# A change to a kernel

A Trainium2 kernel in Tile. Each change is traced through the code before it is run; then its result is given, and at the end why.

## The reference

~~~python
import numpy as np
import jax
import jax.numpy as jnp
def _softmax(x, axis=-1):
    return jax.nn.softmax(x, axis=axis)
def _gelu(x):
    return jax.nn.gelu(x, approximate=True)
def _silu(x):
    return jax.nn.silu(x)
def _sigmoid(x):
    return jax.nn.sigmoid(x)
def _layernorm(x, axis=-1, eps=1e-05):
    m = jnp.mean(x, axis=axis, keepdims=True)
    v = jnp.var(x, axis=axis, keepdims=True)
    return (x - m) / jnp.sqrt(v + eps)
def _scatter_add(tgt, idx, src, axis=0):
    return tgt.at[idx].add(src)
def _segment_sum(src, seg, n):
    return jax.ops.segment_sum(src, seg, n)
kernel_name = 'mk_seq_postln_d1_jaxref_r4_92fd38'
def setup_inputs(seed: int=0):
    np.random.seed(seed)
    _w = jnp.asarray
    def _L0_attn_setup():
        import jax, jax.numpy as jnp
        import numpy as np
        EMBED_DIM = 256
        PROJ_DIM = 64
        key = jax.random.key(seed)
        kx, kq, kk = jax.random.split(key, 3)
        x = jax.random.normal(kx, (8, 1024, EMBED_DIM), dtype=jnp.float32)
        scale = 1.0 / PROJ_DIM ** 0.5
        q_proj = jax.random.normal(kq, (EMBED_DIM, PROJ_DIM), dtype=jnp.float32) * scale
        k_proj = jax.random.normal(kk, (EMBED_DIM, PROJ_DIM), dtype=jnp.float32) * scale
        return {'x': x, 'q_proj': q_proj, 'k_proj': k_proj}
    _L0_attn_in = _L0_attn_setup()
    def _L0_ffn_setup():
        import jax, jax.numpy as jnp
        import numpy as np
        B, S, D, H, E, F, K = (2, 256, 256, 16, 8, 1024, 2)
        EPS = 1e-05
        def _layernorm(x, g, b):
            mu = jnp.mean(x, axis=-1, keepdims=True)
            var = jnp.mean(jnp.square(x - mu), axis=-1, keepdims=True)
            return (x - mu) * jax.lax.rsqrt(var + EPS) * g + b
        key = jax.random.key(seed)
        ks = jax.random.split(key, 12)
        w = lambda k, shape: jax.random.normal(k, shape, dtype=jnp.float32) * 0.02
        return {'x': jax.random.normal(ks[0], (B, S, D), dtype=jnp.float32), 'ln1_g': jnp.ones((D,), jnp.float32), 'ln1_b': jnp.zeros((D,), jnp.float32), 'ln2_g': jnp.ones((D,), jnp.float32), 'ln2_b': jnp.zeros((D,), jnp.float32), 'Wq': w(ks[1], (D, D)), 'Wk': w(ks[2], (D, D)), 'Wv': w(ks[3], (D, D)), 'Wo': w(ks[4], (D, D)), 'Wg': w(ks[5], (D, E)), 'W1': w(ks[6], (E, D, F)), 'b1': jnp.zeros((E, F), jnp.float32), 'W2': w(ks[7], (E, F, D)), 'b2': jnp.zeros((E, D), jnp.float32)}
    _L0_ffn_in = _L0_ffn_setup()
    _d = {'L0_attn_x': _L0_attn_in['x'], 'L0_attn_q_proj': _L0_attn_in['q_proj'], 'L0_attn_k_proj': _L0_attn_in['k_proj'], 'L0_ffn_ln1_g': _L0_ffn_in['ln1_g'], 'L0_ffn_ln1_b': _L0_ffn_in['ln1_b'], 'L0_ffn_ln2_g': _L0_ffn_in['ln2_g'], 'L0_ffn_ln2_b': _L0_ffn_in['ln2_b'], 'L0_ffn_Wq': _L0_ffn_in['Wq'], 'L0_ffn_Wk': _L0_ffn_in['Wk'], 'L0_ffn_Wv': _L0_ffn_in['Wv'], 'L0_ffn_Wo': _L0_ffn_in['Wo'], 'L0_ffn_Wg': _L0_ffn_in['Wg'], 'L0_ffn_W1': _L0_ffn_in['W1'], 'L0_ffn_b1': _L0_ffn_in['b1'], 'L0_ffn_W2': _L0_ffn_in['W2'], 'L0_ffn_b2': _L0_ffn_in['b2']}
    _x0 = _d['L0_attn_x']
    _d['L0_attn_x'] = jax.random.normal(jax.random.fold_in(jax.random.key(seed), 1), (1, 4096, 256), dtype=_x0.dtype)
    del _x0
    return _d
def reference(L0_attn_x, L0_attn_q_proj, L0_attn_k_proj, L0_ffn_ln1_g, L0_ffn_ln1_b, L0_ffn_ln2_g, L0_ffn_ln2_b, L0_ffn_Wq, L0_ffn_Wk, L0_ffn_Wv, L0_ffn_Wo, L0_ffn_Wg, L0_ffn_W1, L0_ffn_b1, L0_ffn_W2, L0_ffn_b2):
    def _L0_attn_ref(x, q_proj, k_proj):
        import jax, jax.numpy as jnp
        import numpy as np
        EMBED_DIM = 256
        PROJ_DIM = 64
        q_prime = jnp.exp(jnp.einsum('bld,de->ble', x, q_proj))
        k_prime = jnp.exp(jnp.einsum('bld,de->ble', x, k_proj))
        kv = jnp.einsum('ble,bld->bed', k_prime, x)
        num = jnp.einsum('ble,bed->bld', q_prime, kv)
        z = 1.0 / (jnp.sum(q_prime, axis=-1, keepdims=True) + 1e-08)
        return num * z
    def _L0_ffn_ref(x, ln1_g, ln1_b, ln2_g, ln2_b, Wq, Wk, Wv, Wo, Wg, W1, b1, W2, b2):
        import jax, jax.numpy as jnp
        import numpy as np
        B, S, D, H, E, F, K = (2, 256, 256, 16, 8, 1024, 2)
        EPS = 1e-05
        def _layernorm(x, g, b):
            mu = jnp.mean(x, axis=-1, keepdims=True)
            var = jnp.mean(jnp.square(x - mu), axis=-1, keepdims=True)
            return (x - mu) * jax.lax.rsqrt(var + EPS) * g + b
        Bb, Ss, Dd = x.shape
        Dh = Dd // H
        h = _layernorm(x, ln1_g, ln1_b)
        q = (h @ Wq).reshape(Bb, Ss, H, Dh)
        k = (h @ Wk).reshape(Bb, Ss, H, Dh)
        v = (h @ Wv).reshape(Bb, Ss, H, Dh)
        scores = jnp.einsum('bqhd,bkhd->bhqk', q, k) / jnp.sqrt(jnp.float32(Dh))
        attn = jax.nn.softmax(scores, axis=-1)
        ctx = jnp.einsum('bhqk,bkhd->bqhd', attn, v).reshape(Bb, Ss, Dd)
        x = x + ctx @ Wo
        m = _layernorm(x, ln2_g, ln2_b)
        xt = m.reshape(-1, Dd)
        T = xt.shape[0]
        probs = jax.nn.softmax(xt @ Wg, axis=-1)
        wts, idx = jax.lax.top_k(probs, K)
        wts = wts / jnp.sum(wts, axis=-1, keepdims=True)
        h1 = jax.nn.gelu(jnp.einsum('td,edf->etf', xt, W1) + b1[:, None, :])
        ye = jnp.einsum('etf,efd->etd', h1, W2) + b2[:, None, :]
        sel = ye[idx, jnp.arange(T)[:, None], :]
        moe_out = jnp.sum(wts[..., None] * sel, axis=1).reshape(Bb, Ss, Dd)
        return x + moe_out
    x = L0_attn_x
    x = _layernorm(x + _L0_attn_ref(x, L0_attn_q_proj, L0_attn_k_proj), axis=-1)
    x = _layernorm(x + _L0_ffn_ref(x, L0_ffn_ln1_g, L0_ffn_ln1_b, L0_ffn_ln2_g, L0_ffn_ln2_b, L0_ffn_Wq, L0_ffn_Wk, L0_ffn_Wv, L0_ffn_Wo, L0_ffn_Wg, L0_ffn_W1, L0_ffn_b1, L0_ffn_W2, L0_ffn_b2), axis=-1)
    return x
_drawn_inputs = setup_inputs
def setup_inputs(seed=0):
    import zlib
    import numpy as np
    out = dict(_drawn_inputs(seed))
    spreads = {'L0_ffn_ln1_g': (1.0, 0.6),
     'L0_ffn_ln1_b': (0.0, 0.8),
     'L0_ffn_ln2_g': (1.0, 0.6),
     'L0_ffn_ln2_b': (0.0, 0.409),
     'L0_ffn_b1': (0.0, 0.618),
     'L0_ffn_b2': (0.0, 0.1)}
    factors = {'L0_ffn_Wq': 8.0, 'L0_ffn_Wk': 8.0}
    for name, (base, spread) in spreads.items():
        noise = np.random.default_rng([zlib.crc32(name.encode()), seed]).standard_normal(out[name].shape)
        drawn = base * np.exp(spread * noise) if base else spread * noise
        out[name] = jnp.asarray(drawn.astype(out[name].dtype))
    for name, factor in factors.items():
        out[name] = (out[name] * factor).astype(out[name].dtype)
    return out
~~~

## The kernel

This version passes the check below. Parts that the changes do not touch are left out, as marked.

~~~python
from collections import deque
from contextlib import ExitStack
import concourse.bass as bass
import concourse.tile as tile
from concourse import mybir
from concourse.bass import ds
from concourse.masks import make_identity
from concourse._compat import with_exitstack
F32 = mybir.dt.float32
F16 = mybir.dt.float16
I32 = mybir.dt.int32
U32 = mybir.dt.uint32
AF = mybir.ActivationFunctionType
ALU = mybir.AluOpType
AX = mybir.AxisListType
PSUM = bass.MemoryType.PSUM
DRAM = bass.MemoryType.DRAM
@with_exitstack
def kernel_body(
    ctx: ExitStack,
    tc: tile.TileContext,
    x: bass.AP,
    q_proj: bass.AP,
    k_proj: bass.AP,
    ln1_g: bass.AP,
    ln1_b: bass.AP,
    ln2_g: bass.AP,
    ln2_b: bass.AP,
    wq: bass.AP,
    wk: bass.AP,
    wv: bass.AP,
    wo: bass.AP,
    wg: bass.AP,
    w1: bass.AP,
    b1: bass.AP,
    w2: bass.AP,
    b2: bass.AP,
    out: bass.AP,
):
    nc = tc.nc
    P = 128
    N, D = x.shape
    NT = N // P
    CH = 512
    NC = N // CH
    TPC = CH // P
    H, DH = 16, 16
    NP = H // 2
    NG = 4
    E = wg.shape[1]
    F = w1.shape[2]
    FT = F // P
    KD = D // P
    LR = q_proj.shape[1]
    EPS = 1e-5
    MS = 32768.0
    VW = DH + 1
    BLK = 256
    NBLK = 2 * N // BLK + E - 1
    NEARLY = 6
    NLIST = E * N + BLK
    PAD_CODE = 4 * N - 1
    LEAD = 8
    NGRP = NC * NG
    dram = ctx.enter_context(tc.tile_pool(name="dram", bufs=1, space=DRAM))
    cp = ctx.enter_context(tc.tile_pool(name="cp", bufs=1))
    qh_d = dram.tile([2, P, N], F16, name="qh_d")
    ql_d = dram.tile([2, P, N], F16, name="ql_d")
    kh_d = dram.tile([2, P, N], F16, name="kh_d")
    kl_d = dram.tile([2, P, N], F16, name="kl_d")
    x2_d = dram.tile([N, D], F32, name="x2_d")
    list_d = dram.tile([NLIST, 1], I32, name="list_d")
    y_d = dram.tile([2 * N, D], F32, name="y_d")
    w1s_d = dram.tile([E, 2, P, KD, F], F16, name="w1s_d")
    w2s_d = dram.tile([E, 2, P, FT, D], F16, name="w2s_d")
    sc_d = dram.tile([E, P, KD + FT], F32, name="sc_d")
    ident = cp.tile([P, P], F32, name="ident")
    make_identity(nc, ident)
    ident16 = cp.tile([P, P], F16, name="ident16")
    nc.vector.tensor_copy(ident16, ident)
    ones = cp.tile([P, P], F32, name="ones")
    nc.vector.memset(ones, 1.0)
    tri = cp.tile([P, P], F32, name="tri")
    nc.gpsimd.affine_select(
        tri, ones, pattern=[[1, P]], compare_op=ALU.is_gt, fill=0.0, base=0, channel_multiplier=-1
    )
    mhalf = cp.tile([P, 8], F32, name="mhalf")
    nc.vector.memset(mhalf, -0.5)
    iota_i = cp.tile([P, E], I32, name="iota_i")
    nc.gpsimd.iota(iota_i, pattern=[[1, E]], base=0, channel_multiplier=0)
    iota8 = cp.tile([P, E], F32, name="iota8")
    nc.vector.tensor_copy(iota8, iota_i)
    iotap_i = cp.tile([P, 1], I32, name="iotap_i")
    nc.gpsimd.iota(iotap_i, pattern=[[1, 1]], base=0, channel_multiplier=1)
    iotap = cp.tile([P, 1], F32, name="iotap")
    nc.vector.tensor_copy(iotap, iotap_i)
    off = cp.tile([P, E], F32, name="off")
    nc.vector.tensor_scalar(off, iota8, float(N), None, ALU.mult)
    code = cp.tile([P, NT, 2], I32, name="code")
    nc.gpsimd.iota(code, pattern=[[2 * P, NT], [1, 2]], base=0, channel_multiplier=2)
    lnp = cp.tile([P, 4, KD], F32, name="lnp")
    wo_sb = cp.tile([P, KD, D], F32, name="wo_sb")
    wg_sb = cp.tile([P, KD, E], F32, name="wg_sb")
    wts = cp.tile([P, NT, 2], F32, name="wts")
    mainst = ExitStack()
    mp = mainst.enter_context(tc.tile_pool(name="mp", bufs=1))
    xs = cp.tile([P, NT, D], F32, name="xs")
    ks = mp.tile([P, NP, N], F16, name="ks")
    vs = mp.tile([P, NT, H * VW + 16], F32, name="vs")
    qsz = [mp.tile([P, 4, CH], F16, name=f"qsz{i}") for i in range(4)]
    for t in qsz:
        nc.gpsimd.memset(t, 0.0)
    nc.gpsimd.memset(vs, 1.0)
    czero = mp.tile([2, CH], F16, name="czero")
    nc.vector.memset(czero, 0.0)
    smp = mainst.enter_context(tc.tile_pool(name="smp", bufs=2))
    ps1st = ExitStack()
    def rstd(dst, var):
        n = var.shape[1]
        nc.vector.tensor_scalar(dst, var, EPS, None, ALU.add)
        nc.gpsimd.tensor_tensor(dst, dst, mhalf[:, :n], ALU.pow)
    def half_exponent(v, up, down):
        nc.vector.tensor_scalar(
            up.bitcast(I32), v.bitcast(I32), 1, 0x3F800000, ALU.logical_shift_right, ALU.bitwise_and
        )
        nc.vector.tensor_scalar(up.bitcast(I32), up.bitcast(I32), 64 << 23, None, ALU.add)
        nc.vector.tensor_scalar(down.bitcast(I32), up.bitcast(I32), -1, 254 << 23, ALU.mult, ALU.add)
    pha = ExitStack()
    wp = pha.enter_context(tc.tile_pool(name="wp", bufs=1))
    ckst = wp.tile([16, CH], F16, name="ckst")
# ... lines 131 to 133 left out
    qkp = wp.tile([P, KD, 2 * LR], F32, name="qkp")
    wq_sb = wp.tile([P, KD, D], F32, name="wq_sb")
    wk_sb = wp.tile([P, KD, D], F32, name="wk_sb")
    wv_sb = wp.tile([P, KD, D], F32, name="wv_sb")
# ... lines 138 to 154 left out
    qkT = wp.tile([P, N], F32, name="qkT")
    kv_sb = wp.tile([LR, D + 1], F32, name="kv_sb")
    nc.vector.memset(kv_sb[:, D : D + 1], 1.0)
    qscale = wp.tile([P, 2], F32, name="qscale")
    kscale = wp.tile([P, 2], F32, name="kscale")
    with tc.tile_pool(name="a1", bufs=2) as a1, tc.tile_pool(name="a1p", bufs=2, space=PSUM) as a1p:
        def balance():
            bnd = a1.tile([P, KD], F32, name="bnd", bufs=1)
            bnd2 = a1.tile([P, KD], F32, name="bnd2", bufs=1)
# ... lines 164 to 166 left out
            pb = a1p.tile([P, 4], F32, name="pb", bufs=1)
            for i, w in enumerate((wq_sb, wk_sb)):
                aw = a1.tile([P, KD, D], F32, name="aw", bufs=1)
# ... lines 170 to 177 left out
            bb = a1.tile([P, 4], F32, name="bb", bufs=1)
            nc.vector.tensor_scalar(bb, pb, 1e-18, 1e18, ALU.max, ALU.min)
            ratio = a1.tile([P, 2], F32, name="ratio", bufs=1)
# ... lines 181 to 184 left out
        pkv = a1p.tile([LR, D], F32, name="pkv", bufs=1)
        for c in range(NC):
            if c == NC - 2:
                balance()
            xT = a1.tile([P, KD, CH], F32, name="xT")
            for kt in range(KD):
                pt = a1p.tile([P, CH], F32, name="pt")
# ... lines 192 to 199 left out
            pq = a1p.tile([P, CH], F32, name="pq")
# ... lines 201 to 203 left out
            pk = a1p.tile([P, TPC, LR], F32, name="pk", bufs=1)
# ... lines 205 to 207 left out
            kpr = a1.tile([P, TPC, LR], F32, name="kpr")
# ... lines 209 to 215 left out
    stg = pha.enter_context(tc.tile_pool(name="stg", bufs=2))
    a2 = pha.enter_context(tc.tile_pool(name="a2", bufs=2))
    ps1 = ps1st.enter_context(tc.tile_pool(name="ps1", bufs=3, space=PSUM))
    a2pst = ExitStack()
    a2p = a2pst.enter_context(tc.tile_pool(name="a2p", bufs=1, space=PSUM))
    def load_q(G):
        qc, g = divmod(G, NG)
        dst = qsz[G % 4].rearrange("p (a b) n -> p a b n", b=2)
        for hd in range(2):
            for r0, src in ((0, qh_d), (16, ql_d), (32, qh_d)):
                nc.sync.dma_start(
                    dst[64 * hd + r0 : 64 * hd + r0 + 16, :, hd, :],
                    src[hd, 32 * g : 32 * g + 32, qc * CH : (qc + 1) * CH].rearrange(
                        "(p d) n -> d p n", d=DH
                    ),
                )
            nc.sync.dma_start(
                dst[64 * hd + 48 : 64 * hd + 50, :, hd, :],
                czero.unsqueeze(1).to_broadcast([2, 2, CH]),
            )
    mxs = {}
    def s1_tile(G, hq, kc):
        hl, qt = divmod(hq, TPC)
        if G not in mxs:
            mxs[G] = smp.tile([P, 16, 8], F32, name="mx")
        pr = 2 * (G % NG) + hl // 2
        s1 = ps1.tile([P, CH], F32, name="s1")
        nc.tensor.matmul(
            s1, qsz[G % 4][:, hl, qt * P : (qt + 1) * P], ks[:, pr, kc * CH : (kc + 1) * CH],
            start=True, stop=True,
        )
        nc.vector.tensor_reduce(mxs[G][:, hq, kc : kc + 1], s1, AX.X, ALU.max)
    fst = {}
    def front_a(c):
        xc = xs[:, c * TPC : (c + 1) * TPC, :]
        f = fst[c] = {
            "mv": a2.tile([P, 2, TPC, 2], F32, name="mv", bufs=3),
            "rs": a2.tile([P, 2, TPC], F32, name="rs", bufs=3),
            "nb": a2.tile([P, 2, TPC], F32, name="nb", bufs=3),
            "bs": a2.tile([P, 2, TPC, 6], F32, name="bs", bufs=3),
        }
        den = a2.tile([P, TPC], F32, name="den")
        for j2 in range(2):
            js = (2 * j2, 2 * j2 + 1)
            pns = []
            for j in js:
                t = c * TPC + j
                pn = a2p.tile([P, D + 1], F32, name="pn", bufs=2)
# ... lines 264 to 279 left out
    def norm(f, i, dst, src):
        rs, nb = f["rs"][:, i, :], f["nb"][:, i, :]
        nc.vector.scalar_tensor_tensor(nb, f["mv"][:, i, :, 0], -1.0, rs, ALU.mult, ALU.mult)
        for j in range(TPC):
            nc.scalar.activation(
                dst[:, j, :], src[:, j, :], AF.Identity, bias=nb[:, j : j + 1], scale=rs[:, j : j + 1]
            )
    def front_b(c):
# ... lines 288 to 297 left out
        f["xh"] = a2.tile([P, TPC, D], F32, name="xh")
        norm(f, 1, f["xh"], xc)
        yield
    def front_t(c):
        xh = fst.pop(c)["xh"]
        hT = a2.tile([P, KD, CH], F32, name="hT")
        hTs[c] = hT
        for kt in range(KD):
            pt = a2p.tile([P, CH], F32, name="pp", bufs=3)
            for j in range(TPC):
                nc.tensor.transpose(pt[:, j * P : (j + 1) * P], xh[:, j, kt * P : (kt + 1) * P], ident)
            nc.scalar.activation(
                hT[:, kt, :], pt, AF.Identity, bias=lnp[:, 1, kt : kt + 1], scale=lnp[:, 0, kt : kt + 1]
            )
        yield
    def back(c):
        hT = hTs.pop(c)
        for w, scale, hi_d, lo_d in ((wk_sb, kscale, kh_d, kl_d), (wq_sb, qscale, qh_d, ql_d)):
            for hd in range(2):
                ps = a2p.tile([P, CH], F32, name="pp", bufs=3)
# ... lines 318 to 322 left out
                hi = stg.tile([P, CH], F16, name="hi")
                lo = stg.tile([P, CH], F16, name="lo")
                full = stg.tile([P, CH], F32, name="full")
# ... lines 326 to 342 left out
        for i in range(2):
            pv = a2p.tile([P, 2, D], F32, name="pp", bufs=3)
# ... lines 345 to 357 left out
    NS1 = NGRP * 32 * 4
    att = ExitStack()
    with tc.manual_schedule():
        def emit_s1(i):
            G, r = divmod(i, 128)
            kc, hq = divmod(r, 16)
            s1_tile(G, hq, kc)
        def m_gen(G):
            mx = mxs.pop(G)
            mm = smp.tile([P, 2 * TPC, 2], F32, name="mm")
# ... lines 368 to 372 left out
            pk = smp.tile([P, 2 * TPC, 2, 2], F16, name="pkm")
            res = smp.tile([P, 2 * TPC, 2], F32, name="resm")
# ... lines 375 to 383 left out
                )
            st = smp.tile([8, CH], F16, name="mst")
            nc.scalar.copy(st, pm[:8, :CH])
            msc = dram.tile([8, CH], F16, name="msc", bufs=2)
            nc.sync.dma_start(msc, st)
            dst = qsz[G % 4].rearrange("p (a b) n -> p a b n", b=2)
            for hd in range(2):
                nc.sync.dma_start(
                    dst[64 * hd + 48 : 64 * hd + 50, :, hd, :],
                    msc[4 * hd : 4 * hd + 4, :].rearrange("(r a) n -> r a n", r=2),
                )
        cur = [0]
        stores = []
        pace = [2]
        def misc():
            return banks[((cur[0] - 2) // 32 + 1) % 2]
        mgens = []
        chain = deque()
        def run_fill():
            for g in list(mgens):
                if next(g, 1):
                    mgens.remove(g)
            while chain and cur[0] % pace[0] == 0:
                if next(chain[0], 1):
                    chain.popleft()
                    continue
                break
        s1i = 128
        for i in range(NC + 3):
            gen = {
                "A": front_a(i) if i < NC else iter(()),
                "B": front_b(i - 1) if 1 <= i <= NC else iter(()),
                "T": front_t(i - 2) if 2 <= i < NC + 2 else iter(()),
                "K": back(i - 2) if 2 <= i < NC + 2 else iter(()),
            }
            s1q = deque((hq, i - 3) for hq in range(16)) if i >= 3 else deque()
            for n, step in enumerate("TABKAKBAKKBKK"):
                next(gen[step], None)
                for _ in range(1 + (n in (0, 5, 9))):
                    if s1q:
                        s1_tile(0, *s1q.popleft())
            while s1q:
                s1_tile(0, *s1q.popleft())
            if 5 <= i < NC + 2:
                for _ in range(4):
                    emit_s1(s1i)
                    s1i += 1
        a2pst.close()
        psb = att.enter_context(tc.tile_pool(name="psb", bufs=1, space=PSUM))
        banks = [psb.tile([P, CH], F32, name=f"bank{i}") for i in range(2)]
        ps2 = att.enter_context(tc.tile_pool(name="ps2", bufs=3, space=PSUM))
        mgens.append(m_gen(0))
        while s1i < 128 + 4 * LEAD:
            for _ in range(4):
                emit_s1(s1i)
                s1i += 1
            run_fill()
        pha.close()
        pp = att.enter_context(tc.tile_pool(name="pp", bufs=10))
        cx = att.enter_context(tc.tile_pool(name="cx", bufs=2))
        pts = {}
        ctxs = {}
        def emit_s2(T, j):
            G, kt = divmod(T, 32)
            pr = 2 * (G % NG) + j // 2
            r0 = 64 * (j % 2)
            s2 = ps2.tile([P, CH], F32, name="s2")
            nc.tensor.matmul(
                s2, ks[r0 : r0 + 50, pr, kt * P : (kt + 1) * P], qsz[G % 4][r0 : r0 + 50, j, :],
                start=True, stop=True,
            )
            p = pp.tile([P, CH], F32, name="p")
            nc.scalar.activation(p, s2, AF.Exp)
            pts[T, j] = p
        def emit_av(T):
            if T < 0:
                return
            G, kt = divmod(T, 32)
            bank = banks[G % 2]
            for j in range(4):
                h = 4 * (G % NG) + j
                nc.tensor.matmul(
                    bank[32 * j : 32 * j + 32, :], vs[:, kt, h * VW : h * VW + 32], pts.pop((T, j)),
                    start=(kt == 0), stop=(kt == 31), tile_position=(0, 32 * j),
                )
            if kt == 31:
                avs = cx.tile([P, CH], F32, name="avs", bufs=1)
                nc.scalar.copy(avs, bank)
                mgens.append(ctx_gen(G, avs))
        def ctx_gen(G, avs):
            qc, g = divmod(G, NG)
            yield
            if g == 0:
                ctxs[qc] = cx.tile([P, TPC, D], F32, name="ctxs")
            bank = misc()
            for qt in range(TPC):
                nc.tensor.transpose(bank[:, qt * P : (qt + 1) * P], avs[:, qt * P : (qt + 1) * P], ident)
            pt = bank.rearrange("p (a c) -> p a c", c=32)
            rc = cx.tile([P, 16], F32, name="rc")
            nc.vector.reciprocal(rc, pt[:, :, DH])
            dst = ctxs[qc][:, :, g * 64 : g * 64 + 64].rearrange("p q (h d) -> p q h d", d=DH)
            for qt in range(TPC):
                nc.vector.tensor_tensor(
                    dst[:, qt], pt[:, 4 * qt : 4 * qt + 4, :DH],
                    rc[:, 4 * qt : 4 * qt + 4].unsqueeze(2).to_broadcast([P, 4, DH]), ALU.mult,
                )
            if g == NG - 1:
                chain.append(chunk_gen(qc))
            yield
        def half_gen(qc, half, ctxt, lg, misc, tags=("ctxT", "x2", "xh2", "mT")):
            t0 = qc * TPC + 2 * half
            bank = misc()
            for j in range(2):
                for kt in range(KD):
                    nc.tensor.transpose(
                        bank[:, (2 * kt + j) * P : (2 * kt + j + 1) * P],
                        ctxt[:, 2 * half + j, kt * P : (kt + 1) * P], ident,
                    )
            ctxT = cx.tile([P, KD, 2 * P], F32, name="ctxT", tag=tags[0], bufs=1)
# ... lines 503 to 512 left out
            x2 = cx.tile([P, 2, D], F32, name="x2", tag=tags[1], bufs=1)
# ... lines 514 to 516 left out
            bs = cx.tile([P, 2, 6], F32, name="bs2")
            mv = cx.tile([P, 2, 2], F32, name="mv2")
            rs = cx.tile([P, 2], F32, name="rs2")
# ... lines 520 to 525 left out
            xh = cx.tile([P, 2, D], F32, name="xh2", tag=tags[2], bufs=2 if tags[2] == "ctxs" else 1)
            for j in range(2):
                nc.vector.tensor_scalar(
                    xh[:, j, :], x2[:, j, :], mv[:, j, 0:1], rs[:, j : j + 1], ALU.subtract, ALU.mult
                )
            nc.sync.dma_start(
                x2_d[t0 * P : (t0 + 2) * P, :].rearrange("(j p) d -> p j d", p=P), xh
            )
            yield
            bank = misc()
            for j in range(2):
                for kt in range(KD):
                    nc.tensor.transpose(
                        bank[:, (2 * kt + j) * P : (2 * kt + j + 1) * P],
                        xh[:, j, kt * P : (kt + 1) * P], ident,
                    )
            mT = cx.tile([P, KD, 2 * P], F32, name="mT", tag=tags[3], bufs=1)
# ... lines 543 to 559 left out
        def chunk_gen(qc):
            ctxt = ctxs.pop(qc)
            lg = cx.tile([P, TPC, E], F32, name="lg")
# ... lines 563 to 574 left out
            s4 = cx.tile([P, TPC], F32, name="s4")
            nc.vector.tensor_reduce(s4, lg, AX.X, ALU.max)
            nc.vector.tensor_tensor(lg, lg, s4.unsqueeze(2).to_broadcast([P, TPC, E]), ALU.subtract)
            pr = cx.tile([P, TPC, E], F32, name="pr")
# ... lines 579 to 583 left out
            m8 = cx.tile([P, TPC, 8], F32, name="m8")
            i8 = cx.tile([P, TPC, 8], U32, name="i8")
# ... lines 586 to 597 left out
            NA = TPC * 2
            fi = cx.tile([P, NA], F32, name="fi")
            nc.vector.tensor_copy(fi.rearrange("p (j k) -> p j k", k=2), i8[:, :, 0:2])
            A = cx.tile([P, NA, E], F32, name="A")
# ... lines 602 to 605 left out
            pre = cx.tile([P, NA + 1, E], F32, name="pre")
# ... lines 607 to 611 left out
            W = (NA + 1) * E
# ... lines 613 to 618 left out
            base = cx.tile([P, NA, E], F32, name="base")
# ... lines 620 to 626 left out
            sl = cx.tile([P, NA], F32, name="sl")
            nc.vector.tensor_reduce(sl, base, AX.X, ALU.add)
            sli = cx.tile([P, NA], I32, name="sli")
# ... lines 630 to 646 left out
        def split_gen():
            for e in range(E):
                sc = cx.tile([P, KD + FT], F32, name="sc", bufs=1)
                dn = cx.tile([P, KD + FT], F32, name="dn", bufs=1)
                for u in range(4):
                    wf = cx.tile([P, F], F32, name="wf", bufs=1)
                    hi = cx.tile([P, F], F16, name="whi", bufs=1)
                    lo = cx.tile([P, F], F16, name="wlo", bufs=1)
                    sm = cx.tile([P, 4], F32, name="sm", bufs=1)
# ... lines 656 to 665 left out
                    W = F // nsc
                    yield
                    yield
                    for i in range(nsc):
                        cs = slice(i * W, (i + 1) * W)
                        nc.scalar.activation(lo[:, cs], wf[:, cs], AF.Abs, accum_out=sm[:, i : i + 1])
                        yield
                    half_exponent(sm[:, :nsc], sc[:, c0 : c0 + nsc], dn[:, c0 : c0 + nsc])
                    yield
                    for i in range(4):
# ... lines 676 to 689 left out
                    yield
                nc.sync.dma_start(sc_d[e], sc)
                yield
        bg = split_gen()
        padt = cx.tile([P, NLIST // P], I32, name="padt", tag="mT", bufs=1)
        nc.vector.memset(padt, PAD_CODE)
        nc.sync.dma_start(list_d.rearrange("(p n) o -> p (n o)", p=P), padt)
        tabs = [cp.tile([P, 2], I32, name=f"tab{i}") for i in range(2)]
        done = cp.tile([P, E], F32, name="done")
        def table_gen(late):
            small = {
                n: cx.tile([P, E], F32, name="tb_" + n, bufs=1) for n in ("nb", "cum", "ex", "ind", "tmp")
            }
            nb, cum, ex, ind, tmp = (small[n] for n in ("nb", "cum", "ex", "ind", "tmp"))
            ci = cx.tile([P, E], I32, name="tb_ci", bufs=1)
            row = cx.tile([P, 3], F32, name="tb_row", bufs=1)
            nc.vector.scalar_tensor_tensor(nb, iota8, -float(N), off, ALU.mult, ALU.add)
            nc.vector.tensor_scalar(ci, nb, float(BLK - 1) if late else 0.0, None, ALU.add)
            nc.vector.tensor_scalar(ci, ci, BLK.bit_length() - 1, None, ALU.logical_shift_right)
            nc.vector.tensor_copy(nb, ci)
            if late:
                nc.vector.tensor_tensor(nb, nb, done, ALU.subtract)
            yield
            nc.vector.tensor_copy(cum[:, 0:1], nb[:, 0:1])
            for e in range(1, E):
                nc.vector.tensor_tensor(cum[:, e : e + 1], cum[:, e - 1 : e], nb[:, e : e + 1], ALU.add)
                if e % 4 == 3:
                    yield
            nc.vector.tensor_tensor(ex, cum, nb, ALU.subtract)
            nc.vector.tensor_scalar(ind, ex, iotap, None, ALU.is_le)
            nc.vector.tensor_scalar(tmp, cum, iotap, None, ALU.is_le)
            nc.vector.tensor_tensor(ind, ind, tmp, ALU.subtract)
            yield
            nc.vector.tensor_reduce(row[:, 2:3], ind, AX.X, ALU.add)
            nc.vector.tensor_tensor(tmp, ind, iota8, ALU.mult)
            nc.vector.tensor_reduce(row[:, 1:2], tmp, AX.X, ALU.add)
            if late:
                nc.vector.tensor_tensor(tmp, done, ex, ALU.subtract)
                nc.vector.tensor_scalar(tmp, tmp, iotap, float(BLK), ALU.add, ALU.mult)
            else:
                nc.vector.tensor_scalar(tmp, ex, -1.0, iotap, ALU.mult, ALU.add)
                nc.vector.tensor_scalar(tmp, tmp, float(BLK), None, ALU.mult)
            yield
            nc.vector.scalar_tensor_tensor(tmp, iota8, float(N), tmp, ALU.mult, ALU.add)
            nc.vector.tensor_tensor(tmp, tmp, ind, ALU.mult)
            nc.vector.tensor_reduce(row[:, 0:1], tmp, AX.X, ALU.add)
            nc.vector.tensor_scalar(row[:, 2:3], row[:, 2:3], -float(E * N), float(E * N), ALU.mult, ALU.add)
            nc.vector.tensor_tensor(row[:, 0:1], row[:, 0:1], row[:, 2:3], ALU.add)
            nc.vector.tensor_copy(tabs[late], row[:, 0:2])
            yield
            if not late:
                nc.vector.tensor_scalar(tmp, cum, float(NEARLY), None, ALU.min)
                nc.vector.tensor_scalar(ex, ex, float(NEARLY), None, ALU.min)
                nc.vector.tensor_tensor(done, tmp, ex, ALU.subtract)
                yield
        vflat = vs.rearrange("p a b -> p (a b)")
        rings, top = {}, [0]
        def ring(name, words, bufs):
            rings[name] = (top[0], words, bufs, [0])
            top[0] += words * bufs
        for name, words, bufs in (
            ("xf", 512, 1), ("xh", 256, 2), ("xl", 256, 2), ("hh", 1024, 2), ("hl", 1024, 2),
            ("h1", 512, 3), ("yt", 256, 4), ("b2", 256, 3),
        ):
            ring(name, words, bufs)
        assert top[0] <= vflat.shape[1]
        def room(name, dt):
            base, words, bufs, n = rings[name]
            i = base + words * (n[0] % bufs)
            n[0] += 1
            v = vflat[:, i : i + words]
            return v if dt is F32 else v.bitcast(dt)
        NB = NBLK
        blk = {}
        y_stores = []
        xgs = []
        def moe_list(b):
            s = blk[b] = {}
            late = b >= NEARLY
            i = b - NEARLY if late else b
            tab = tabs[late]
            rrow = nc.sync.value_load(tab[i : i + 1, 0:1], min_val=0, max_val=E * N)
            re = nc.sync.value_load(tab[i : i + 1, 1:2], min_val=0, max_val=E - 1)
            es = s["es"] = ds(re, 1)
            s["lt"] = cx.tile([P, 2], I32, name="lt", bufs=8)
            ld = nc.sync.dma_start(s["lt"], list_d[ds(rrow, BLK), :].rearrange("(p j) o -> p (j o)", j=2))
            for ins in stores:
                tc.add_manual_dep(
                    ld.ins, ins.name,
                    mybir.DependencyInfo(mybir.DependencyClass.Sync, mybir.DependencyReason.DATA),
                    reason="the whole list",
                )
            s["sc"] = cx.tile([P, KD + FT], F32, name="sct", bufs=7)
            nc.sync.dma_start(s["sc"], sc_d[es].rearrange("o p f -> p (o f)"))
            s["b1"] = cx.tile([P, FT], F32, name="b1t", bufs=7)
            nc.sync.dma_start(s["b1"], b1[es].rearrange("o p f -> p (o f)"))
            s["b2d"] = b2[es, :]
        def moe_load(b):
            s = blk[b]
            for k, (n, src) in enumerate((("w1", w1s_d), ("w2", w2s_d))):
                s[n] = ks[:, 2 * (b % 4) + k, :].rearrange("p (h n) -> p h n", h=2)
                nc.sync.dma_start(s[n], src[s["es"]].rearrange("o h p c f -> p (o h) (c f)"))
            gi = cx.tile([P, 2], I32, name="gi", bufs=3)
            nc.vector.tensor_scalar(gi, s["lt"], 1, None, ALU.logical_shift_right)
            nc.vector.tensor_scalar(gi, gi, N - 1, None, ALU.min)
            if not xgs:
                xgs.append(cx.tile([P, 2, 2, D], F32, name="wf", bufs=1))
            s["xg"] = xgs[0][:, b % 2]
            for j in range(2):
                nc.gpsimd.indirect_dma_start(
                    out=s["xg"][:, j, :], out_offset=None,
                    in_=x2_d if b >= NEARLY else x2_d[: N - CH, :],
                    in_offset=bass.IndirectOffsetOnAxis(ap=gi[:, j : j + 1], axis=0),
                )
            s["gb"] = cx.tile([P, 2, KD], F32, name="gb", bufs=3)
            for i in range(2):
                nc.vector.tensor_tensor(s["gb"][:, i, :], lnp[:, 2 + i, :], s["sc"][:, :KD], ALU.mult)
        def moe_x(b):
            s = blk[b]
            pt = ps2.tile([P, CH], F32, name="s2")
            for kt in range(KD):
                for j in range(2):
                    nc.tensor.transpose(
                        pt[:, (2 * kt + j) * P : (2 * kt + j + 1) * P],
                        s["xg"][:, j, kt * P : (kt + 1) * P], ident,
                    )
            xf = room("xf", F32)
            s["xh"] = room("xh", F16)
            s["xl"] = room("xl", F16)
            for kt in range(KD):
                cs = slice(kt * BLK, (kt + 1) * BLK)
                for dst in (s["xh"], xf):
                    nc.scalar.activation(
                        dst[:, cs], pt[:, cs], AF.Identity,
                        bias=s["gb"][:, 1, kt : kt + 1], scale=s["gb"][:, 0, kt : kt + 1],
                    )
            nc.vector.tensor_tensor(s["xl"], xf, s["xh"], ALU.subtract)
            s["b2"] = room("b2", F32)
            nc.sync.dma_start(s["b2"], s["b2d"].to_broadcast([P, D]))
        def moe_up(b):
            s = blk[b]
            w = s["w1"].rearrange("p h (k f) -> p h k f", k=KD)
            s["hh"] = room("hh", F16).rearrange("p (f n) -> p f n", f=FT)
            s["hl"] = room("hl", F16).rearrange("p (f n) -> p f n", f=FT)
            for f2 in range(FT // 2):
                ph = ps1.tile([P, CH], F32, name="s1").rearrange("p (i n) -> p i n", i=2)
                h = room("h1", F32).rearrange("p (i n) -> p i n", i=2)
                for i in range(2):
                    f = 2 * f2 + i
                    ops = [(hw, kt, m) for kt in range(KD) for hw, m in ((0, "xh"), (0, "xl"), (1, "xh"))]
                    for n, (hw, kt, m) in enumerate(ops):
                        nc.tensor.matmul(
                            ph[:, i, :], w[:, hw, kt, f * P : (f + 1) * P],
# ... lines 843 to 845 left out
                for i in range(2):
                    f = 2 * f2 + i
                    nc.scalar.activation(
                        h[:, i, :], ph[:, i, :], AF.Gelu_apprx_tanh, bias=s["b1"][:, f : f + 1]
                    )
                for i in range(2):
                    f = 2 * f2 + i
                    sf = s["sc"][:, KD + f : KD + f + 1]
                    nc.vector.tensor_scalar(s["hh"][:, f, :], h[:, i, :], sf, None, ALU.mult)
                    nc.vector.scalar_tensor_tensor(
                        s["hl"][:, f, :], h[:, i, :], sf, s["hh"][:, f, :], ALU.mult, ALU.subtract
                    )
                yield
        def moe_down(b):
            s = blk.pop(b)
            w = s["w2"].rearrange("p h (c d) -> p h c d", c=FT)
            for j in range(2):
                py = ps2.tile([P, CH], F32, name="s2")[:, :D]
                ops = [(hw, f, m) for f in range(FT) for hw, m in ((0, "hh"), (1, "hh"), (0, "hl"))]
                for n, (hw, f, m) in enumerate(ops):
                    nc.tensor.matmul(
                        py, s[m][:, f, j * P : (j + 1) * P], w[:, hw, f, :],
                        start=(n == 0), stop=(n == len(ops) - 1),
                    )
                    if n == 11:
                        yield
                yt = room("yt", F32)
                nc.vector.tensor_tensor(yt, py, s["b2"], ALU.add)
                si = cx.tile([P, 1], I32, name="si", bufs=4)
                nc.gpsimd.tensor_copy(si, s["lt"][:, j : j + 1])
                ins = nc.gpsimd.indirect_dma_start(
                    out=y_d, out_offset=bass.IndirectOffsetOnAxis(ap=si, axis=0),
                    in_=yt, in_offset=None, bounds_check=2 * N - 1, oob_is_err=False,
                )
                for other in y_stores:
                    tc.declare_no_dep(ins.ins, other, reason="distinct rows")
                y_stores.append(ins.ins)
                yield
        def early_gen():
            yield from table_gen(0)
            for b in range(NEARLY):
                moe_list(b)
                yield
            for b in range(2):
                moe_load(b)
                yield
        NSTEP = NGRP * 32
        for T in range(NSTEP + 2):
            cur[0] = T
            emit_av(T - 2)
            def s1():
                nonlocal s1i
                if s1i < NS1:
                    emit_s1(s1i)
                    s1i += 1
                    if s1i % 128 == 0:
                        mgens.append(m_gen(s1i // 128 - 1))
            s1()
            if T < NSTEP:
                emit_s2(T, 0)
                emit_s2(T, 1)
            s1()
            s1()
            if T < NSTEP:
                emit_s2(T, 2)
                emit_s2(T, 3)
            s1()
            run_fill()
            if T >= 32 and T % 3:
                next(bg, None)
            if T % 32 == 8 and T // 32 + 2 < NGRP:
                load_q(T // 32 + 2)
        assert not chain and next(bg, 1)
        pace[0] = 1
        moe_x(0)
        for b in range(NB + 1):
            if b + 2 == NEARLY:
                while mgens or chain:
                    run_fill()
            if b + 2 < NB:
                if b + 2 >= NEARLY:
                    moe_list(b + 2)
                moe_load(b + 2)
            up = moe_up(b) if b < NB else iter(())
            down = moe_down(b - 1) if b >= 1 else iter(())
            for n in range(5):
                next(up, None)
                run_fill()
                if n == 1 and b + 1 < NB:
                    moe_x(b + 1)
                next(down, None)
                run_fill()
    att.close()
    ps1st.close()
    mainst.close()
    with tc.tile_pool(name="fin", bufs=3) as fin:
        yys = []
        for c in range(NC):
            yy = fin.tile([P, TPC, 2, D], F32, name="yy", bufs=NC)
            ld = nc.sync.dma_start(
                yy, y_d[2 * c * CH : 2 * (c + 1) * CH, :].rearrange("(j p k) d -> p j k d", p=P, k=2)
            )
            for ins in y_stores:
                tc.add_manual_dep(
                    ld.ins, ins.name,
                    mybir.DependencyInfo(mybir.DependencyClass.Sync, mybir.DependencyReason.DATA),
                    reason="all rows",
                )
            yys.append(yy)
        for c in range(NC):
            yy = yys[c]
            bs = fin.tile([P, TPC, 6], F32, name="bs3")
            mv = fin.tile([P, TPC, 2], F32, name="mv3")
            rs = fin.tile([P, TPC], F32, name="rs3")
            nb = fin.tile([P, TPC], F32, name="nb3")
            xc = xs[:, c * TPC : (c + 1) * TPC, :]
            for j in range(TPC):
                t = c * TPC + j
                nc.scalar.activation(yy[:, j, 0, :], yy[:, j, 0, :], AF.Copy, scale=wts[:, t, 0:1])
            nc.gpsimd.tensor_tensor(xc, xc, yy[:, :, 0, :], ALU.add)
            for j in range(TPC):
                t = c * TPC + j
                nc.vector.scalar_tensor_tensor(
                    xc[:, j, :], yy[:, j, 1, :], wts[:, t, 1:2], xc[:, j, :], ALU.mult, ALU.add
                )
                nc.vector.bn_stats(bs[:, j, :], xc[:, j, :])
                nc.vector.bn_aggr(mv[:, j, :], bs[:, j, :])
            rstd(rs, mv[:, :, 1])
            nc.vector.scalar_tensor_tensor(nb, mv[:, :, 0], -1.0, rs, ALU.mult, ALU.mult)
            o = fin.tile([P, TPC, D], F32, name="o")
            for j in range(TPC):
                nc.scalar.activation(
                    o[:, j, :], xc[:, j, :], AF.Identity, bias=nb[:, j : j + 1], scale=rs[:, j : j + 1]
                )
            nc.sync.dma_start(out[c * CH : (c + 1) * CH, :].rearrange("(j p) d -> p j d", p=P), o)
_OUT_SHAPE = (4096, 256)
def _layouts(inputs):
    import numpy as _np
    a = {k: _np.asarray(v) for k, v in inputs.items()}
    def cols(v):
        return v.reshape(2, 128).T
    def heads(w):
        return w.reshape(256, 8, 2, 16).transpose(0, 2, 1, 3).reshape(256, 256)
    p = "L0_ffn_"
    res = {
        "x": a["L0_attn_x"].reshape(4096, 256),
        "q_proj": a["L0_attn_q_proj"],
        "k_proj": a["L0_attn_k_proj"],
        "ln1_g": cols(a[p + "ln1_g"]),
        "ln1_b": cols(a[p + "ln1_b"]),
# ... lines 996 to 1002 left out
        "w1": a[p + "W1"],
        "b1": a[p + "b1"].reshape(8, 8, 128).transpose(0, 2, 1),
        "w2": a[p + "W2"],
        "b2": a[p + "b2"],
    }
    return {k: _np.ascontiguousarray(v) for k, v in res.items()}
def kernel(**inputs):
# ... lines 1010 to 1015 left out
    for name, a in _layouts(inputs).items():
        arrays[f"in_{name}_dram"] = a
        args.append(
            nc.dram_tensor(f"in_{name}_dram", a.shape, _mybir.dt.from_np(a.dtype), kind="ExternalInput").ap()
        )
    args.append(nc.dram_tensor("out_0_dram", _OUT_SHAPE, F32, kind="ExternalOutput").ap())
# ... lines 1022 to 1026 left out
~~~

## The check

Each version is built for the chip and then run in the instruction-level simulator with its race detector on. The run must end, and the outputs must be finite and agree with the reference within bounds. A version can fail by a data race, a semaphore race, a deadlock, NaN or inf, wrong values, a read of memory that it has not written, or a refusal by the build. The simulator fills memory that was never written with NaN and refuses most reads of bytes that still belong to an earlier tile. Tile gives a tile its slot at its first write; tiles of one tag take their slots in the order in which the code first writes them, while other ready work may be reordered; a deadlock over slots is found when the kernel is built.

## Change 1, to the kernel above

~~~diff
--- before.py
+++ after.py
@@ -57,10 +57,11 @@
     VW = DH + 1
     BLK = 256
     NBLK = 2 * N // BLK + E - 1
-    NEARLY = 6
+    NEARLY = 7
     NLIST = E * N + BLK
     PAD_CODE = 4 * N - 1
     LEAD = 8
+    DBL = 1
     NGRP = NC * NG
     dram = ctx.enter_context(tc.tile_pool(name="dram", bufs=1, space=DRAM))
     cp = ctx.enter_context(tc.tile_pool(name="cp", bufs=1))
@@ -439,7 +440,7 @@
                 s1i += 1
             run_fill()
         pha.close()
-        pp = att.enter_context(tc.tile_pool(name="pp", bufs=10))
+        pp = att.enter_context(tc.tile_pool(name="pp", bufs=9))
         cx = att.enter_context(tc.tile_pool(name="cx", bufs=2))
         pts = {}
         ctxs = {}
@@ -771,7 +772,7 @@
             rrow = nc.sync.value_load(tab[i : i + 1, 0:1], min_val=0, max_val=E * N)
             re = nc.sync.value_load(tab[i : i + 1, 1:2], min_val=0, max_val=E - 1)
             es = s["es"] = ds(re, 1)
-            s["lt"] = cx.tile([P, 2], I32, name="lt", bufs=8)
+            s["lt"] = cx.tile([P, 2], I32, name="lt", bufs=9)
             ld = nc.sync.dma_start(s["lt"], list_d[ds(rrow, BLK), :].rearrange("(p j) o -> p (j o)", j=2))
             for ins in stores:
                 tc.add_manual_dep(
@@ -779,9 +780,9 @@
                     mybir.DependencyInfo(mybir.DependencyClass.Sync, mybir.DependencyReason.DATA),
                     reason="the whole list",
                 )
-            s["sc"] = cx.tile([P, KD + FT], F32, name="sct", bufs=7)
+            s["sc"] = cx.tile([P, KD + FT], F32, name="sct", bufs=8)
             nc.sync.dma_start(s["sc"], sc_d[es].rearrange("o p f -> p (o f)"))
-            s["b1"] = cx.tile([P, FT], F32, name="b1t", bufs=7)
+            s["b1"] = cx.tile([P, FT], F32, name="b1t", bufs=8)
             nc.sync.dma_start(s["b1"], b1[es].rearrange("o p f -> p (o f)"))
             s["b2d"] = b2[es, :]
         def moe_load(b):
@@ -913,11 +914,12 @@
             run_fill()
             if T >= 32 and T % 3:
                 next(bg, None)
+            if T == NSTEP - 8:
+                moe_x(0)
             if T % 32 == 8 and T // 32 + 2 < NGRP:
                 load_q(T // 32 + 2)
         assert not chain and next(bg, 1)
         pace[0] = 1
-        moe_x(0)
         for b in range(NB + 1):
             if b + 2 == NEARLY:
                 while mgens or chain:
@@ -934,7 +936,7 @@
                 if n == 1 and b + 1 < NB:
                     moe_x(b + 1)
                 next(down, None)
-                run_fill()
+                if DBL: run_fill()
     att.close()
     ps1st.close()
     mainst.close()
~~~

### Trace

1. The hunks, in order.
 - `NEARLY` goes from 6 to 7. It moves the early/late split of the blocks, the `tabs` index, the flush point and the clamp on `done`. `DBL = 1` is a new Python constant.
 - The `pp` pool has 9 slots instead of 10 for tag `p`.
 - `lt` goes from 8 to 9 slots; `sct` and `b1t` go from 7 to 8.
 - `moe_x(0)` moves from after the T loop to inside it, at `T == NSTEP - 8`. It touches one `ps2` bank, the rings `xf`, `xh`, `xl` and `b2` inside `vs`, and one DMA.
 - The last `run_fill()` is guarded by `if DBL`.

2. `NEARLY = 7`. The late index is `b - NEARLY`. `NBLK` is 2*4096/256 + 7 = 39, so the late index runs from 0 to 31 and the early one from 0 to 6, both within the 128 rows of `tabs`. Are there seven full early blocks? The first seven chunks give 2*3584 = 7168 assignments over 8 experts. With at most 255 left over in each, at least (7168 - 2040)/256, so 21 blocks, are full. Seven are available.

3. The flush `if b + 2 == NEARLY` now falls at b = 5. At b = 4, `moe_load(6)` takes the branch `x2_d[: N - CH, :]`, which matches a list built from the first seven chunks. At b = 5 the flush comes first, then `moe_list(7)` uses `tabs[1]`. The order of late table and late list is kept.

4. Slots of the list tags. Seven early lists are live before block 0 is done. List 7 is written at b = 5, when `moe_down` for blocks 0 to 3 has been emitted in full, leaving 4, 5 and 6 live. Nine `lt` and eight `sct` and `b1t` slots cover that. The growth is 8 + 40 + 32 bytes per partition before any padding, against 2048 given back by `pp`.

5. `pp` with 9 slots. At step T, `emit_av(T - 2)` is issued before the four `emit_s2` of T. Live then are the four tiles of T-1 and up to four of T, eight in all. Can the ninth request wait on something behind it? At T = 2 tiles 0 to 7 hold slots, and AV of step 0 is already ahead on TensorE, so the slots of tiles 0 to 3 come free without later work. With nine slots the cycle does not form.

6. `if DBL: run_fill()` with `DBL = 1` calls exactly as before.

7. The moved `moe_x(0)`: does `blk[0]` hold its inputs by then? NSTEP is 32*32 = 1024, so the call comes at T = 1016. `early_gen` fills `blk[0]`, but where it enters `chain` is not printed (chunk_gen is partly left out). Chunk 6 ends with G = 27, whose last AV is at T = 897. From there 118 steps remain, one chain step every two at most, about 59. `early_gen` needs some 7 table steps, 7 lists and 1 load before block 0 is ready. That leaves room for over 40 steps of the chunk; how many it takes is not visible.

8. PSUM for the moved call. `pt = ps2.tile(... name="s2")` joins the `s2` tag with three slots. The previous `s2` tiles are read by Exp activations already emitted, and `pt` is read by the activations inside `moe_x`. Nothing here waits on later work. The operands are fp32 transposes into PSUM and ScalarE activations, unchanged in kind.

9. Where do the rings lie? `vflat` is `vs` flattened, with rows of 16*17 + 16 = 288 words for each key tile. Bases by running total: xf 0, xh 512, xl 1024, hh 1536, hl 3584, h1 5632, yt 7168, b2 8192, end 8960. So `moe_x(0)` writes words 0 to 511 (`xf`), 512 to 767 (`xh`), 1024 to 1279 (`xl`) and 8192 to 8447 (`b2`).

10. Which parts of `vs` are still to be read at T = 1016? `emit_av(T - 2)` at the top of that step handles step 1014, which is G = 31, kt = 22. The calls for kt = 23 to 31 come at T = 1017 to 1025. The words of `xf`, `xh` and `xl` lie in kt 0 to 4, already read for G = 31, the last group. Those writes follow the last AV reads of their rows in program order and Tile's tracking holds them behind those matmuls.

11. `b2` is different. kt = 28 occupies words 8064 to 8351 and kt = 29 words 8352 to 8639. For G = 31, g = 3, heads are 12 to 15, read as `vs[:, kt, h * VW : h * VW + 32]`: columns 204 to 235, 221 to 252, 238 to 269, 255 to 286. At kt = 28 these are words 8268 to 8350, entirely inside 8192 to 8447. At kt = 29 they start at 8556, past the ring slot.

12. Order of the two accesses. `nc.sync.dma_start(s["b2"], s["b2d"].to_broadcast([P, D]))` is emitted at T = 1016. The AV matmul for kt = 28 is emitted at `emit_av(1020)`, the top of T = 1022. The ring is a view of the tile `vs`, so Tile sees a write followed by a read and makes the matmul wait for the DMA. No race arises and no foreign tile is involved. The matmul reads the bias row b2[76..158] of the block's expert in place of the V values.

13. What follows in numbers? For query chunk 7 and heads 12 to 15, all 128 keys of tile 28 contribute `p * b2` instead of `p * v`. The column `DH`, which was 1.0 from `nc.gpsimd.memset(vs, 1.0)`, becomes a bias entry of spread 0.1, so the denominator taken by `nc.vector.reciprocal(rc, pt[:, :, DH])` is wrong too. All values stay finite. `wq` and `wk` are scaled by 8, so attention is sharp and some of the 512 queries put much of their weight in that tile. Their context is replaced, then passes through `wo`, the layer norms and the top-2 routing, which may choose another expert. Errors of that size in rows 3584 to 4095 should exceed the bounds.

14. Weighing. The slot and table changes are consistent. The overwrite of V rows by `b2` is certain on every schedule, since program order fixes it. A missing `blk[0]` at T = 1016 would stop the build earlier but rests on unseen yields and looks unlikely. An infinite reciprocal would need an exact zero sum. The forecast is finite, wrong values.

Verdict before the run: it gives wrong values (chance of passing: 4 in 100).

### Result

The version gave wrong values.

~~~text
output 0 (1, 4096, 256): relative error 4.447e-02 (under 2e-2 is asked for); farthest at (0, 3989, 228): -1.8898963928222656 for 1.9352116584777832
~~~

## Trying a fix

Steps 11 to 13 hold. Row 3989 of the message lies in query chunk 7, whose AV still needs key tiles 28 and later when `moe_x(0)` writes `b2`. The repair must keep the early call off unread rows of `vs`. Placing ring `b2` directly after `xl` does that without delaying its DMA.

~~~diff
--- before.py
+++ after.py
@@ -750,6 +750,6 @@
             top[0] += words * bufs
         for name, words, bufs in (
-            ("xf", 512, 1), ("xh", 256, 2), ("xl", 256, 2), ("hh", 1024, 2), ("hl", 1024, 2),
-            ("h1", 512, 3), ("yt", 256, 4), ("b2", 256, 3),
+            ("xf", 512, 1), ("xh", 256, 2), ("xl", 256, 2), ("b2", 256, 3), ("hh", 1024, 2),
+            ("hl", 1024, 2), ("h1", 512, 3), ("yt", 256, 4),
         ):
             ring(name, words, bufs)
~~~

The `b2` ring now spans words 1536 to 2303, key tiles 5 to 7, and T = 1016 has already emitted AV through tile 22 of the last group. The total stays 8960 words, and `hh`, `hl`, `h1` and `yt` are first written after the T loop. Slot counts do not change. The remaining risk is a second value fault from `NEARLY = 7` hidden by this one, which the early table arithmetic makes unlikely. Chance of passing: 91 in 100.

The patched version passed the check.

The run confirms that the `b2` ring was the fault; the patched version was not run on a chip. The patch cures it: the bias row now lands in `vs` words whose last AV read is already issued. It keeps the whole change, the early `moe_x(0)` and its DMA included. Issuing only that DMA after the T loop would also do, at the cost of its early start. `NEARLY = 7` and the slot counts were not tested alone.

## Why change 1 failed

Tile keeps the order in which the code makes overlapping accesses; it cannot know that a read issued later wanted the older bytes. A ring slot laid over `vs` may therefore be written only after the last AV matmul on its words has been issued. Before the change, `moe_x(0)` came after the T loop, when every AV matmul had been issued. A chip would be harmed too: the code orders the wrong bytes before the read. It was not run there.

The trace in hindsight. The forecast was right. Steps 11 and 12 decided it, the one by the words, the other by the order, and both hold. Step 7 rested on left-out lines of `chunk_gen`; the run got far enough to give values, so `blk[0]` was filled in time. Step 13's "should exceed the bounds" was an estimate, and the relative error 4.447e-02 against 2e-2 bears it out. Step 14's exact zero sum left no reported trace: the message gives finite values.

To carry over. When a call that writes into a buffer reused from an earlier phase is moved before that phase ends, compute the word range of every ring it writes, DMA targets included, against the reads still to be issued: dependency tracking keeps a wrong program order faithfully.
